# A change to a kernel

A Trainium2 kernel in raw Bass. Each change is traced through the code before it is run; then its result is given, and at the end why.

## The inputs

From the reference program:

~~~python
kernel_name = 'mk_sandwich_d2_jaxref_r8_1597f1'
~~~

The reference program's inputs, by name, type and shape:

~~~text
L0_attn_hidden_states: float32 [1, 2048, 256]
L0_attn_w_qa: float32 [192, 256]
L0_attn_q_a_ln_w: float32 [192]
L0_attn_w_qb: float32 [3072, 192]
L0_attn_w_kva: float32 [128, 256]
L0_attn_kv_a_ln_w: float32 [64]
L0_attn_w_kvb: float32 [4096, 64]
L0_attn_w_o: float32 [256, 2048]
L0_ffn_gate_weight: float32 [8, 256]
L0_ffn_gate_w: float32 [8, 176, 256]
L0_ffn_up_w: float32 [8, 176, 256]
L0_ffn_down_w: float32 [8, 256, 176]
L0_ffn_sh_gate_w: float32 [352, 256]
L0_ffn_sh_up_w: float32 [352, 256]
L0_ffn_sh_down_w: float32 [256, 352]
L1_attn_W_in: float32 [256, 256]
L1_attn_b_in: float32 [256]
L1_attn_W_gate: float32 [256, 256]
L1_attn_b_gate: float32 [256]
L1_attn_forget_lambda: float32 [256]
L1_ffn_wq_gate: int32 [704, 256]
L1_ffn_s_gate: float32 [704]
L1_ffn_wq_up: int32 [704, 256]
L1_ffn_s_up: float32 [704]
L1_ffn_wq_down: int32 [256, 704]
L1_ffn_s_down: float32 [256]
~~~

## The kernel

This version passes the check below. Parts that the changes do not touch are left out, as marked.

~~~python
from contextlib import ExitStack
import numpy as np
import concourse.bass as bass
from concourse import mybir
F32 = mybir.dt.float32
F32R = mybir.dt.float32r
BF16 = mybir.dt.bfloat16
F16 = mybir.dt.float16
I32 = mybir.dt.int32
ALU = mybir.AluOpType
ACT = mybir.ActivationFunctionType
AX = mybir.AxisListType
P = 128
T = 2048
D = 256
KD = D // P
NT = T // P
BT = 512
NB = T // BT
TPB = BT // P
H, QL, KVL, DN, DR, DV = 16, 192, 64, 128, 64, 128
DQ = KVL + DR
LAT = QL + KVL + DR
SCALE = float(DN + DR) ** -0.5
LN_EPS, RMS_EPS = 1e-5, 1e-6
MASKED = -1e30
NE, FE, FS = 8, 176, 352
# ... lines 28 to 35 left out
class Chain:
    def __init__(self, eng, sem):
        self.eng, self.sem, self.n = eng, sem, 0
    def inc(self, ins):
        self.n += 1
        ins.then_inc(self.sem, 1)
    def wait(self):
        self.eng.wait_ge(self.sem, self.n)
def f(ap):
    return ap.bitcast(F32)
def build(nc, x, w_lat, w_qn, w_qpe, w_kn, w_v, w_o, q_ln, kv_ln, cos2, sin2, gw, wg, wu, wd, sel,
          l_in, l_gate, l_b, l_lam, qg, qu, qd, sg, su, sd, out):
    with ExitStack() as whole:
        sems = {}
        def sem(name):
            if name not in sems:
                sems[name] = whole.enter_context(nc.semaphore(name))
            return sems[name]
        used = {}
        def own(name):
            used[name] = used.get(name, 0) + 1
            return f"{name}_{used[name]}"
        def sb(ctx, name, shape, dt=F32):
            return ctx.enter_context(nc.sbuf_tensor(own(name), shape, dt))
        def ps(ctx, name, shape, dt=F32):
            return ctx.enter_context(nc.psum_tensor(own(name), shape, dt))
        def phase_end():
            nums = sorted(s.num for s in sems.values())
            nc.all_engine_barrier(sems_to_clear=range(nums[0], nums[-1] + 1))
        for name in ("dma_x", "dma_w", "dma_w2", "dma_w3", "dma_out", "gp", "dv", "ac", "a1", "a2", "a3", "a4", "p1", "p2", "p3", "p4", "p5",
                     "v1", "v2", "v3", "v4", "v5", "v6", "g1", "g2", "g3", "projected", "q_copied", "roped", "q_turned", "q_hi", "q_lo",
                     "scored", "maximum", "exped", "p_turned", "p_hi", "p_lo", "valued", "o_out"):
            sem(name)
        X = sb(whole, "X", [P, NT, D])
        ident = sb(whole, "ident", [P, P])
        identb = sb(whole, "identb", [P, P], BF16)
        maskb = sb(whole, "maskb", [P, P], BF16)
        mhalf = sb(whole, "mhalf", [P, NT * 2])
        stats = sb(whole, "stats", [P, NT, 6])
        mv = sb(whole, "mv", [P, NT, 2])
        rs = sb(whole, "rs", [P, NT])
        nmr = sb(whole, "nmr", [P, NT])
        def pool_rsqrt(pool, ch, dst, src, eps, scale=1.0):
            ch.inc(pool.tensor_scalar(dst, src, scale, eps, ALU.mult, ALU.add))
            ch.wait()
            return pool.tensor_tensor(dst, dst, mhalf[:, 0:dst.shape[1]], ALU.pow)
        def add_normed(dve, ch, t, y, tmp, varied="v2", read="v5"):
            ch.inc(dve.bn_stats(stats[:, t, :], y))
            ch.wait()
            dve.bn_aggr(mv[:, t, :], stats[:, t, :]).then_inc(sem(varied), 1)
            dve.wait_ge(sem("g1"), t + 1)
            ch.inc(dve.scalar_tensor_tensor(out=nmr[:, t:t + 1], in0=mv[:, t, 0:1], scalar=-1.0, in1=rs[:, t:t + 1],
                                            op0=ALU.mult, op1=ALU.mult))
            ch.wait()
            dve.tensor_scalar(tmp, y, rs[:, t:t + 1], nmr[:, t:t + 1], ALU.mult, ALU.add).then_inc(sem(read), 1)
            dve.wait_ge(sem(read), t + 1)
            dve.tensor_tensor(X[:, t, :], X[:, t, :], tmp, ALU.add).then_inc(sem("v6"), 1)
        with ExitStack() as att:
            kT_hi = sb(att, "kT_hi", [P, T], F32R)
            kT_lo = sb(att, "kT_lo", [P, T], F32R)
            c_hi = sb(att, "c_hi", [P, NT, 66], F16)
            c_lo = sb(att, "c_lo", [P, NT, 66], F16)
            cqT0 = sb(att, "cqT0", [P, T])
            cqT1 = sb(att, "cqT1", [QL - P, T])
            Wq0 = sb(att, "Wq0", [P, (H + 1) * DQ])
            Wq1 = sb(att, "Wq1", [QL - P, (H + 1) * DQ])
            Wvo_hi = sb(att, "Wvo_hi", [P, H // 2, D], F32R)
            Wvo_lo = sb(att, "Wvo_lo", [P, H // 2, D], F32R)
            cs = sb(att, "cs", [P, NT, DR])
            sn = sb(att, "sn", [P, NT, DR])
            with ExitStack() as pre:
                wl = sb(pre, "wl", [P, KD, LAT])
                wqn = sb(pre, "wqn", [P, H, QL])
                wqp0 = sb(pre, "wqp0", [P, H, DR])
                wqp1 = sb(pre, "wqp1", [QL - P, H, DR])
                wk = sb(pre, "wk", [P, H, KVL])
                wv = sb(pre, "wv", [P, H, KVL])
                wo = sb(pre, "wo", [P, H, D])
# ... lines 114 to 131 stand in the diff
                        for g in range(4):
                            sp.dma_start(X[:, 4 * g:4 * g + 4, :], x[:, 4 * g:4 * g + 4, :]).then_inc(sem("dma_x"), 16)
                        sp.dma_start(wl[:], w_lat).then_inc(sem("dma_w"), 16)
                        sp.dma_start(cs[:], cos2).then_inc(sem("dma_w2"), 16)
                        sp.dma_start(sn[:], sin2).then_inc(sem("dma_w2"), 16)
                    @block.scalar
                    def _(act):
                        w3 = sem("dma_w3")
                        act.dma_start(kln[:], kv_ln.partition_broadcast(P)).then_inc(w3, 16)
                        act.dma_start(qln0[:], q_ln[0:P, :]).then_inc(w3, 16)
                        act.dma_start(qln1[:], q_ln[P:QL, :]).then_inc(w3, 16)
                        act.dma_start(wk[:], w_kn).then_inc(w3, 16)
                        act.dma_start(wqn[:], w_qn).then_inc(w3, 16)
                        act.dma_start(wqp0[:], w_qpe[0:P]).then_inc(w3, 16)
# ... lines 146 to 168 stand in the diff
                        pool.memset(mhalf[:], -0.5)
                        pool.memset(ident[:], 0.0)
                        ch.inc(pool.memset(identb[:], 0.0))
                        ch.inc(pool.memset(maskb[:], 0.0))
                        pool.memset(Wq0[:, H * DQ:], 0.0)
                        pool.memset(Wq1[:, H * DQ:], 0.0)
                        pool.memset(c_hi[:, :, 64:65], 1.0)
                        pool.memset(c_hi[:, :, 65:66], 0.0)
                        ch.inc(pool.memset(c_lo[:, :, 64:66], 0.0))
                        ch.wait()
                        ch.inc(pool.affine_select(out=ident[:], in_=ident[:], compare_op=ALU.not_equal, fill=1.0, base=0,
                                                  pattern=[[-1, P]], channel_multiplier=1))
                        ch.inc(pool.affine_select(out=identb[:], in_=identb[:], compare_op=ALU.not_equal, fill=1.0, base=0,
                                                  pattern=[[-1, P]], channel_multiplier=1))
                        ch.inc(pool.affine_select(out=maskb[:], in_=maskb[:], compare_op=ALU.is_ge, fill=MASKED, base=0,
                                                  pattern=[[-1, P]], channel_multiplier=1))
                        ch.wait()
                        pool.memset(rt[:], 0.0).then_inc(sem("g3"), 1)
                        def deviation(t):
# ... lines 188 to 197 stand in the diff
                            pool.tensor_tensor(rr[:, t, :], rr[:, t, :], mhalf[:, 0:2], ALU.pow).then_inc(sem("g2"), 1)
# ... lines 199 to 247 stand in the diff
                        q0 = Wq0[:, 0:H * DQ].rearrange("p (h d) -> p h d", h=H)
                        q1 = Wq1[:, 0:H * DQ].rearrange("p (h d) -> p h d", h=H)
                        dve.tensor_scalar(q0[:, :, KVL:DQ], wqp0[:], qln0[:], None, ALU.mult)
                        dve.tensor_scalar(q1[:, :, KVL:DQ], wqp1[:], qln1[:], None, ALU.mult)
                        for g in range(2):
                            dve.wait_ge(sem("p4"), g + 1)
                            h8 = slice(8 * g, 8 * g + 8)
                            dve.tensor_scalar(q0[:, h8, 0:KVL], pt[g][:].rearrange("p (h d) -> p h d", h=8), qln0[:], None, ALU.mult)
# ... lines 256 to 263 stand in the diff
                        def transposed(t):
                            if t == 0:
                                pe.wait_ge(sem("g3"), 1)
                            pe.wait_ge(sem("v2"), t + 1)
# ... lines 268 to 297 stand in the diff
                                pe.matmul(pt[g][:, j * 64:(j + 1) * 64], wqn[:, h, 0:P], wk[:, h, :], start=True, stop=True)
                                m = pe.matmul(pl[g][0:64, j * 64:(j + 1) * 64], wqn[:, h, P:QL], wk[:, h, :], start=True, stop=True)
                            m.then_inc(sem("p4"), 1)
                        for j in range(H // 2):
# ... lines 302 to 309 stand in the diff
                qs = sb(loop, "qs", [P, 4, DQ])
                qt = sb(loop, "qt", [P, 2, DR])
                qT_hi = sb(loop, "qT_hi", [P, 2, P], F32R)
                qT_lo = sb(loop, "qT_lo", [P, 2, P], F32R)
                pr = sb(loop, "pr", [P, 3, T])
                pT_hi = sb(loop, "pT_hi", [P, 4, BT], F16)
                pT_lo = sb(loop, "pT_lo", [P, 4, BT], F16)
                cmx = sb(loop, "cmx", [P, 2, 4])
                nmx = sb(loop, "nmx", [P, 4])
                rl = sb(loop, "rl", [P, 2])
                pS = [ps(loop, f"pS{b}", [P, BT]) for b in range(4)]
                pT = [ps(loop, f"pT{b}", [P, BT]) for b in range(2)]
                pO = ps(loop, "pO", [P, BT])
                pQ = ps(loop, "pQ", [P, BT])
# ... lines 324 to 327 left out
                n_chunks = first[NT]
                LEAD = first[1]
                LAG = 2
                QLEAD = 3
# ... lines 332 to 349 left out
                assert behind == n_chunks
                plan += [("values", n_chunks - LAG + k) for k in range(LAG)]
                def head(block, h, lead):
# ... lines 353 to 359 left out
                    def _(pe):
                        def project(p):
                            turned = min(p - 1, max(1, p - QLEAD + 1))
# ... lines 363 to 368 left out
                            sl = slice(t * P, (t + 1) * P)
                            ws = slice(0, DQ) if lead else bass.ds((h + p // NT) * DQ, DQ)
                            pe.matmul(pQ[:, 0:DQ], cqT0[:, sl], Wq0[:, ws], start=True, stop=False)
                            pe.matmul(pQ[:, 0:DQ], cqT1[:, sl], Wq1[:, ws], start=False, stop=True).then_inc(sem("projected"), 1)
                        def turn(p):
# ... lines 374 to 376 left out
                            pe.transpose(pQ[:, P:2 * P], qs[:, p % 4, :], ident[:]).then_inc(sem("q_turned"), 1)
                        def scores(at):
# ... lines 379 to 391 left out
                            pe.matmul(o, qT_lo[:, p % 2], kT_hi[:, ks], start=False, stop=True).then_inc(sem("scored"), 1)
# ... lines 393 to 430 left out
                    def _(act):
                        def q_out(p):
# ... lines 433 to 435 left out
                            act.activation(qs[:, p % 4], pQ[:, 0:DQ], ACT.Copy, scale=SCALE).then_inc(sem("q_copied"), 1)
                        def q_hi(p):
                            done(act, "q_turned", p)
                            act.activation(qT_hi[:, p % 2], pQ[:, P:2 * P], ACT.Copy).then_inc(sem("q_hi"), 1)
                        def exp(at):
                            p, c, n = chunk[at]
                            if c == 0:
                                done(act, "maximum", p)
                                if p >= 3:
                                    done(act, "p_turned", first[p - 2] - 1)
                            act.activation(pr[:, p % 3, c * BT:c * BT + n * P], pS[at % 4][:, 0:n * P], ACT.Exp,
                                           bias=nmx[:, p % 4:p % 4 + 1]).then_inc(sem("exped"), 1)
                        def p_hi(at):
# ... lines 449 to 452 left out
                            act.activation(pT_hi[:, at % 4, 0:n * P], pT[at % 2][:, 0:n * P], ACT.Copy).then_inc(sem("p_hi"), 1)
# ... lines 454 to 461 left out
                        exped = 0
                        scored = LEAD
                        for step, at in plan:
                            if step == "scores":
                                while exped <= at - 4:
                                    exp(exped)
                                    exped += 1
                                if at + 1 in first and at + 1 > scored:
                                    scored = at + 1
                            elif step == "turn":
                                q_hi(at)
                            elif step == "probs":
                                while exped <= at:
# ... lines 475 to 484 stand in the diff
                    def _(pool):
                        ch = Chain(pool, sem("gp"))
                        for p in range(0, 1 + QLEAD) if lead else range(1 + QLEAD, NT + 1 + QLEAD):
                            done(pool, "q_copied", p)
                            q, r, t = qs[:, p % 4, KVL:DQ], qt[:, p % 2], tile_at(p)
                            ch.inc(pool.tensor_tensor(r[:, 0:32], q[:, 32:64], sn[:, t, 0:32], ALU.mult))
                            ch.inc(pool.tensor_tensor(r[:, 32:64], q[:, 0:32], sn[:, t, 32:64], ALU.mult))
                            ch.wait()
                            ch.inc(pool.tensor_tensor(q, q, cs[:, t, :], ALU.mult))
                            ch.wait()
                            pool.tensor_tensor(q, q, r, ALU.add).then_inc(sem("roped"), 1)
                    @block.vector
                    def _(dve):
                        ch = Chain(dve, sem("dv"))
                        def q_lo(p):
                            done(dve, "q_hi", p)
                            dve.tensor_tensor(qT_lo[:, p % 2], pQ[:, P:2 * P], f(qT_hi[:, p % 2]), ALU.subtract).then_inc(sem("q_lo"), 1)
                        def maximum(at):
                            p, c, n = chunk[at]
                            n_c = tile_at(p) // 4 + 1
                            if c == 0 and p >= 4:
                                done(dve, "exped", first[p - 3] - 1)
                            done(dve, "scored", at)
                            whole_ = nmx[:, p % 4:p % 4 + 1]
                            if n_c == 1:
                                dve.tensor_reduce(whole_, pS[at % 4][:, 0:n * P], AX.X, ALU.max, negate=True).then_inc(sem("maximum"), 1)
                                return
                            ch.inc(dve.tensor_reduce(cmx[:, p % 2, c:c + 1], pS[at % 4][:, 0:n * P], AX.X, ALU.max))
                            if c == n_c - 1:
                                ch.wait()
                                dve.tensor_reduce(whole_, cmx[:, p % 2, 0:n_c], AX.X, ALU.max, negate=True).then_inc(sem("maximum"), 1)
                        def p_lo(at):
                            n = chunk[at][2]
                            done(dve, "p_hi", at)
                            dve.tensor_tensor(pT_lo[:, at % 4, 0:n * P], pT[at % 2][:, 0:n * P], pT_hi[:, at % 4, 0:n * P],
                                              ALU.subtract).then_inc(sem("p_lo"), 1)
                        def o_out(p):
                            done(dve, "valued", first[p + 1] - 1)
                            ch.inc(dve.reciprocal(rl[:, p % 2:p % 2 + 1], pO[:, KVL:KVL + 1]))
                            ch.wait()
                            dve.tensor_scalar(O[:, tile_at(p), bass.ds(h * KVL, KVL)], pO[:, 0:KVL], rl[:, p % 2:p % 2 + 1], None,
# ... lines 526 to 532 left out
                        turned = None
                        for step, at in plan:
                            if step != "values" and turned is not None:
                                p_lo(turned)
                                turned = None
# ... lines 538 to 541 left out
                            elif step == "probs":
                                turned = at
                            elif step == "values" and at + 1 in first:
                                o_out(chunk[at][0])
                            if step == "values" and turned is not None:
                                p_lo(turned)
                                turned = None
# ... lines 549 to 555 left out
            with ExitStack() as op:
# ... lines 557 to 559 left out
                pt = [[ps(op, f"po{b}{k}", [P, 512]) for k in range(2)] for b in range(2)]
                py = [ps(op, f"py{b}", [P, 512]) for b in range(2)]
                with nc.Block() as block:
                    @block.tensor
                    def _(pe):
                        def turn(t):
                            for k in range(2):
# ... lines 567 to 570 left out
                                m.then_inc(sem("p1"), 1)
                        turn(0)
                        for t in range(NT):
# ... lines 574 to 584 left out
                            m.then_inc(sem("p2"), 1)
                    @block.scalar
                    def _(act):
                        for t in range(NT):
                            for k in range(2):
                                act.wait_ge(sem("p1"), 2 * t + k + 1)
                                if t >= 2:
                                    act.wait_ge(sem("p2"), t - 1)
                                act.activation(OT_hi[:, t % 2, 4 * k:4 * k + 4], pt[t % 2][k][:].rearrange("p (j n) -> p j n", j=4),
                                               ACT.Copy).then_inc(sem("a1"), 1)
                    @block.gpsimd
                    def _(pool):
                        ch = Chain(pool, sem("gp"))
                        for t in range(NT):
                            pool.wait_ge(sem("v2"), t + 1)
                            pool_rsqrt(pool, ch, rs[:, t:t + 1], mv[:, t, 1:2], LN_EPS).then_inc(sem("g1"), 1)
                    @block.vector
                    def _(dve):
                        ch = Chain(dve, sem("dv"))
                        def split(t):
                            for k in range(2):
                                dve.wait_ge(sem("a1"), 2 * t + k + 1)
                                dve.tensor_tensor(OT_lo[:, t % 2, 4 * k:4 * k + 4], pt[t % 2][k][:].rearrange("p (j n) -> p j n", j=4),
                                                  f(OT_hi[:, t % 2, 4 * k:4 * k + 4]), ALU.subtract).then_inc(sem("v1"), 1)
                        split(0)
                        for t in range(NT):
                            if t + 1 < NT:
                                split(t + 1)
                            dve.wait_ge(sem("p2"), t + 1)
                            add_normed(dve, ch, t, py[t % 2][:, 0:D], tmp[:, t % 2])
                phase_end()
        def turned_norm(xT_hi, xT_lo):
            with ExitStack() as c:
                xn = sb(c, "xn", [P, 4, D])
                pt = [ps(c, f"pt{b}", [P, 512]) for b in range(4)]
                with nc.Block() as block:
                    @block.vector
                    def _(dve):
                        ch = Chain(dve, sem("dv"))
                        def centred(t):
                            dve.wait_ge(sem("g1"), t + 1)
                            if t >= 4:
                                dve.wait_ge(sem("p1"), t - 3)
                            dve.tensor_scalar(xn[:, t % 4, :], X[:, t, :], mv[:, t, 0:1], rs[:, t:t + 1],
                                              ALU.subtract, ALU.mult).then_inc(sem("v2"), 1)
                        def low(t):
                            dve.wait_ge(sem("a1"), t + 1)
                            sl = slice(t * P, (t + 1) * P)
                            dve.tensor_tensor(xT_lo[:, :, sl], pt[t % 4][:, 0:D].rearrange("p (k n) -> p k n", k=KD),
                                              f(xT_hi[:, :, sl]), ALU.subtract).then_inc(sem("v3"), 1)
                        for t in range(NT + 4):
                            if t < NT:
                                ch.inc(dve.bn_stats(stats[:, t, :], X[:, t, :]))
                                ch.wait()
                                dve.bn_aggr(mv[:, t, :], stats[:, t, :]).then_inc(sem("v1"), 1)
# ... lines 640 to 644 left out
                    def _(pool):
                        ch = Chain(pool, sem("gp"))
                        for t in range(NT):
                            pool.wait_ge(sem("v1"), t + 1)
                            pool_rsqrt(pool, ch, rs[:, t:t + 1], mv[:, t, 1:2], LN_EPS).then_inc(sem("g1"), 1)
                    @block.tensor
                    def _(pe):
                        for t in range(NT):
                            pe.wait_ge(sem("v2"), t + 1)
                            if t >= 4:
                                pe.wait_ge(sem("v3"), t - 3)
                            for k in range(KD):
                                m = pe.transpose(pt[t % 4][:, k * P:(k + 1) * P], xn[:, t % 4, k * P:(k + 1) * P], ident[:])
                            m.then_inc(sem("p1"), 1)
                    @block.scalar
                    def _(act):
                        for t in range(NT):
                            act.wait_ge(sem("p1"), t + 1)
                            act.activation(xT_hi[:, :, t * P:(t + 1) * P], pt[t % 4][:, 0:D].rearrange("p (k n) -> p k n", k=KD),
                                           ACT.Copy).then_inc(sem("a1"), 1)
                phase_end()
        def split_weights(parts):
            with ExitStack() as c:
                width = 1760
                raw = sb(c, "raw", [P, 2, width])
                with nc.Block() as block:
                    @block.sync
                    def _(sp):
                        for n, (src, hi, lo) in enumerate(parts):
                            if n >= 2:
                                sp.wait_ge(sem("v1"), n - 1)
# ... lines 676 to 679 left out
                            sp.dma_start(dst, src).then_inc(sem("dma_w" if n % 2 == 0 else "dma_w2"), 16)
                    @block.scalar
                    def _(act):
                        for n, (src, hi, lo) in enumerate(parts):
# ... lines 684 to 688 left out
                            act.activation(hi, r, ACT.Copy).then_inc(sem("a1"), 1)
                    @block.vector
                    def _(dve):
                        for n, (src, hi, lo) in enumerate(parts):
                            dve.wait_ge(sem("a1"), n + 1)
# ... lines 694 to 697 left out
                            dve.tensor_tensor(lo, r, f(hi), ALU.subtract).then_inc(sem("v1"), 1)
                phase_end()
        def gated_ffn(xT, wg_, wu_, wd_, n_m, rows, n_routed=0, selb=None, wT=None, g_scale=None, u_scale=None, store=False):
            with ExitStack() as c:
# ... lines 702 to 711 left out
                N = NB * n_m
# ... lines 713 to 716 left out
                with nc.Block() as block:
                    @block.tensor
                    def _(pe):
                        def up(n):
# ... lines 721 to 723 left out
                            if n >= 2:
                                pe.wait_ge(sem("a1"), n - 1)
# ... lines 726 to 736 left out
                            mm.then_inc(sem("p1"), 1)
                        def down(n):
                            tb, m = divmod(n, n_m)
                            b, r = n % 2, rows[m]
                            pe.wait_ge(sem("a2"), n + 1)
                            pe.wait_ge(sem("v3"), n + 1)
                            if m == 0 and tb:
                                pe.wait_ge(sem("a3"), 2 * tb)
# ... lines 745 to 750 left out
                            mm.then_inc(sem("p2"), 1)
# ... lines 752 to 758 left out
                    def _(act):
                        def silu(n):
                            b, m = n % 2, n % n_m
                            r = rows[m]
                            act.wait_ge(sem("p1"), n + 1)
# ... lines 764 to 766 left out
                            act.activation(sgb[0:r, b], pG[b][0:r, :], ACT.Silu, **kw).then_inc(sem("a1"), 1)
                        silu(0)
                        for n in range(N):
# ... lines 770 to 775 left out
                            if n >= 3:
                                act.wait_ge(sem("p2"), n - 2)
                            act.activation(h_hi[0:r, n % 3], hb[0:r, b], ACT.Copy).then_inc(sem("a2"), 1)
                            if n + 1 < N:
                                silu(n + 1)
                            if m == n_m - 1:
                                act.wait_ge(sem("p2"), n + 1)
                                if tb:
                                    act.wait_ge(sem("v5"), TPB * tb)
                                for k in range(2):
                                    act.activation(y[:, 2 * k:2 * k + 2, :], pY[k][:], ACT.Copy).then_inc(sem("a3"), 1)
                    @block.gpsimd
                    def _(pool):
                        ch = Chain(pool, sem("gp"))
                        for t in range(NT):
                            pool.wait_ge(sem("v4"), t + 1)
# ... lines 792 to 794 left out
                        ch = Chain(dve, sem("dv"))
# ... lines 796 to 798 left out
                            dve.wait_ge(sem("a1"), n + 1)
                            if n >= 2:
                                dve.wait_ge(sem("a2"), n - 1)
                                dve.wait_ge(sem("v3"), n - 1)
# ... lines 803 to 811 left out
                            dve.wait_ge(sem("a3"), 2 * tb + 2)
# ... lines 813 to 818 left out
                            dve.wait_ge(sem("a2"), n + 1)
                            if n >= 3:
                                dve.wait_ge(sem("p2"), n - 2)
                            dve.tensor_tensor(h_lo[0:r, n % 3], hb[0:r, b], f(h_hi[0:r, n % 3]), ALU.subtract).then_inc(sem("v3"), 1)
# ... lines 823 to 836 left out
        with ExitStack() as moe:
# ... lines 838 to 851 left out
            with ExitStack() as c:
                self32 = sb(c, "self32", [3 * NE, FR])
                lgT = sb(c, "lgT", [NE, T])
                L = sb(c, "L", [P, NT, NE])
# ... lines 856 to 870 left out
                        sp.wait_ge(sem("gp"), 1)
# ... lines 872 to 874 left out
                        pool.memset(gwr[:], 0.0).then_inc(sem("gp"), 1)
                        pool.memset(tri[:], 1.0).then_inc(sem("gp"), 1)
                        pool.wait_ge(sem("gp"), 2)
# ... lines 878 to 884 left out
                        act.activation(gw_[0][:], gwr[:], ACT.Copy).then_inc(sem("a1"), 1)
                        for tb in range(NB):
                            act.wait_ge(sem("p1"), tb + 1)
                            act.activation(lgT[:, tb * BT:(tb + 1) * BT], pg[tb % 2][0:NE, :], ACT.Copy).then_inc(sem("a2"), 1)
                        act.wait_ge(sem("v2"), 1)
                        act.activation(S[:], S[:], ACT.Exp).then_inc(sem("a3"), 1)
                        for b in range(2):
                            act.wait_ge(sem("p3"), b + 1)
                            act.activation(wT[:, b * 1024:(b + 1) * 1024], pw[b][0:3 * NE, :], ACT.Copy).then_inc(sem("a4"), 1)
# ... lines 894 to 898 left out
                                pe.wait_ge(sem("a2"), tb - 1)
# ... lines 900 to 904 left out
                            mm.then_inc(sem("p1"), 1)
                        pe.wait_ge(sem("a2"), NB)
                        for t in range(NT):
                            mm = pe.transpose(pr_[:, t * NE:(t + 1) * NE], lgT[:, t * P:(t + 1) * P], ident[0:NE, 0:NE])
                        mm.then_inc(sem("p2"), 1)
                        pe.wait_ge(sem("v3"), 1)
# ... lines 911 to 913 left out
                            mm.then_inc(sem("p3"), 1)
                    @block.vector
                    def _(dve):
                        ch = Chain(dve, sem("dv"))
# ... lines 918 to 932 left out
                        dve.wait_ge(sem("a1"), 1)
                        dve.tensor_tensor(gw_[1][:], gwr[:], f(gw_[0][:]), ALU.subtract).then_inc(sem("v1"), 1)
                        dve.wait_ge(sem("p2"), 1)
# ... lines 936 to 938 left out
                        dve.wait_ge(sem("a3"), 1)
# ... lines 940 to 955 left out
                        dve.tensor_copy(w3[:, :, 2 * NE:3 * NE], M[:]).then_inc(sem("v3"), 1)
# ... lines 957 to 967 left out
                be = sb(c, "be", [P, KD, T])
# ... lines 969 to 986 left out
                                pe.wait_ge(sem("a1"), n - 3)
# ... lines 988 to 994 left out
                            mm.then_inc(sem("p1"), 1)
# ... lines 996 to 1002 left out
                            mm.then_inc(sem("p2"), 1)
# ... lines 1004 to 1006 left out
                        act.wait_ge(sem("v3"), 1)
                        act.activation(z[:, 0, :], z[:, 1, :], ACT.Exp, scale=-1.0).then_inc(sem("a2"), 1)
                        for n, (tb, e, w) in enumerate(gates):
                            act.wait_ge(sem("p1"), n + 1)
                            dst = (si, al)[w][:, e, tb * BT:(tb + 1) * BT]
                            act.activation(dst, pg[n % 4][:], ACT.Sigmoid, bias=lb[:, w, e:e + 1]).then_inc(sem("a1"), 1)
                        act.wait_ge(sem("v3"), 2)
                        act.wait_ge(sem("a1"), len(gates))
                        for e in range(KD):
                            act.activation(al[:, e, :], al[:, e, :], ACT.Exp, scale=z[:, 5, e:e + 1]).then_inc(sem("a3"), 1)
                        for e in range(KD):
                            act.wait_ge(sem("v1"), e + 1)
                            act.activation(be[:, e, :], be[:, e, :], ACT.Sqrt, bias=eps[:]).then_inc(sem("a4"), 1)
# ... lines 1020 to 1022 left out
                        ch = Chain(pool, sem("gp"))
                        for t in range(NT):
                            pool.wait_ge(sem("v4"), t + 1)
# ... lines 1026 to 1028 left out
                        ch = Chain(dve, sem("dv"))
# ... lines 1030 to 1034 left out
                        dve.tensor_tensor(z[:, 1, :], z[:, 1, :], lam[:], ALU.max).then_inc(sem("v3"), 1)
                        dve.wait_ge(sem("a2"), 1)
# ... lines 1037 to 1048 left out
                                                 op0=ALU.mult, op1=ALU.add).then_inc(sem("v3"), 1)
                        for e in range(KD):
                            step(dve.tensor_tensor(xs[:, e, :], f(xT[0][:, e, :]), f(xT[1][:, e, :]), ALU.add))
                        dve.wait_ge(sem("a1"), len(gates))
# ... lines 1053 to 1055 left out
                            dve.wait_ge(sem("a3"), e + 1)
# ... lines 1057 to 1061 left out
                            dve.wait_ge(sem("a4"), e + 1)
# ... lines 1063 to 1065 left out
                            dve.wait_ge(sem("p2"), t + 1)
# ... lines 1067 to 1096 left out
                            dve.wait_ge(sem("a1"), k + 1)
# ... lines 1098 to 1102 left out
                            act.activation(w[0][:], w32[k][:], ACT.Copy).then_inc(sem("a1"), 1)
# ... lines 1104 to 1158 left out
~~~

## The check

Each version is built for the chip and then run in the instruction-level simulator with its race detector on. The run must end, and the outputs must be finite and agree with the reference within bounds. A version can fail by a data race, a semaphore race, a deadlock, NaN or inf, wrong values, a read of memory that it has not written, or a refusal by the build. The simulator fills memory that was never written with NaN and refuses most reads of bytes that still belong to an earlier tile. The race detector takes semaphore waits and drains, with what follows from them, as order. Queue order serves between TensorE's matmuls and transposes, except in the row-tile case below; on another engine it does not order a compute instruction's write after an earlier compute instruction's read, whatever the distance. It also counts as data races, when nothing orders them, two engines on one PSUM bank and 32-partition quadrant, reads included; two matmuls from different row tiles of one tiling mode into one bank and quadrant; and two Pool instructions in which different Q7 cores both read or both write the same 16 partitions, the cores being counted from each operand's start partition. A wait on an engine's compute instruction covers its earlier compute instructions. Most reads of SBUF or PSUM bytes last written under another tensor's name are refused, padding included.

## Change 1, to the kernel above

~~~diff
--- before.py
+++ after.py
@@ -114,18 +114,17 @@
                 qln0 = sb(pre, "qln0", [P, 1])
                 qln1 = sb(pre, "qln1", [QL - P, 1])
                 kln = sb(pre, "kln", [P, KVL])
-                xn = sb(pre, "xn", [P, 2, D])
-                xnT = sb(pre, "xnT", [P, 2, KD, P])
-                lat = sb(pre, "lat", [P, 2, LAT])
-                latn = sb(pre, "latn", [P, 2, LAT])
-                junk = sb(pre, "junk", [P, QL])
+                xn = sb(pre, "xn", [P, 3, D])
+                xnT = sb(pre, "xnT", [P, 3, KD, P])
+                kpe = sb(pre, "kpe", [P, 3, 2, DR])
+                latn = sb(pre, "latn", [P, 3, LAT])
+                junk = sb(pre, "junk", [P, 2, QL])
                 ss = sb(pre, "ss", [P, NT, 2])
                 rr = sb(pre, "rr", [P, NT, 2])
-                rt = sb(pre, "rt", [P, 2, DR])
+                rt = sb(pre, "rt", [P, 3, DR])
                 pt = [ps(pre, f"pt{b}", [P, 512]) for b in range(2)]
-                pl = [ps(pre, f"pl{b}", [P, 512]) for b in range(2)]
-                pk = [ps(pre, f"pk{b}", [P, 512]) for b in range(2)]
-                pa = [ps(pre, f"pa{b}", [P, 512]) for b in range(2)]
+                pl = [ps(pre, f"pl{b}", [P, 512]) for b in range(3)]
+                pk = [ps(pre, f"pk{b}", [P, 512]) for b in range(3)]
                 with nc.Block() as block:
                     @block.sync
                     def _(sp):
@@ -146,23 +145,31 @@
                         act.dma_start(wqp1[:], w_qpe[P:QL]).then_inc(w3, 16)
                         act.dma_start(wv[:], w_v).then_inc(w3, 16)
                         act.dma_start(wo[:], w_o).then_inc(w3, 16)
-                        for t in range(NT):
-                            b = t % 2
-                            act.wait_ge(sem("p1"), t + 1)
-                            if t >= 2:
-                                act.wait_ge(sem("p2"), t - 1)
-                            act.activation(xnT[:, b], pt[b][:, 0:D].rearrange("p (k n) -> p k n", k=KD), ACT.Copy).then_inc(sem("a1"), 1)
-                            act.wait_ge(sem("p2"), t + 1)
-                            if t:
-                                act.wait_ge(sem("a2"), t)
-                            act.activation(junk[:], pl[b][:, 0:QL], ACT.Square, accum_out=ss[:, t, 0:1]).then_inc(sem("ac"), 1)
-                            act.wait_ge(sem("ac"), t + 1)
-                            act.activation(junk[:, 0:KVL], pl[b][:, QL:QL + KVL], ACT.Square,
-                                           accum_out=ss[:, t, 1:2]).then_inc(sem("a2"), 1)
+                        for t in range(NT + 3):
+                            if t < NT:
+                                act.wait_ge(sem("p1"), t + 1)
+                                if t >= 3:
+                                    act.wait_ge(sem("p2"), t - 2)
+                                act.activation(xnT[:, t % 3], pt[t % 2][:, 0:D].rearrange("p (k n) -> p k n", k=KD), ACT.Copy).then_inc(sem("a1"), 1)
+                            if 1 <= t < NT + 1:
+                                u = t - 1
+                                act.wait_ge(sem("p2"), u + 1)
+                                if u:
+                                    act.wait_ge(sem("a2"), 2 * u)
+                                act.activation(junk[:, 0], pl[u % 3][:, 0:QL], ACT.Square, accum_out=ss[:, u, 0:1]).then_inc(sem("a2"), 1)
+                                act.activation(junk[:, 1, 0:KVL], pl[u % 3][:, QL:QL + KVL], ACT.Square,
+                                               accum_out=ss[:, u, 1:2]).then_inc(sem("a2"), 1)
+                            if t >= 3:
+                                u = t - 3
+                                sl = slice(u * P, (u + 1) * P)
+                                act.wait_ge(sem("p3"), u + 1)
+                                act.activation(kT_hi[:, sl], pk[u % 3][:, 2 * P:3 * P], ACT.Copy).then_inc(sem("a4"), 1)
+                                act.activation(cqT0[:, sl], pk[u % 3][:, 0:P], ACT.Copy).then_inc(sem("a4"), 1)
+                                act.activation(cqT1[:, sl], pk[u % 3][0:64, P:2 * P], ACT.Copy).then_inc(sem("a4"), 1)
                         for j in range(H // 2):
                             act.wait_ge(sem("p5"), j + 1)
-                            act.activation(Wvo_hi[0:64, j], pa[j % 2][0:64, 0:D], ACT.Copy).then_inc(sem("a3"), 1)
-                            act.activation(Wvo_hi[64:128, j], pa[j % 2][64:128, D:2 * D], ACT.Copy).then_inc(sem("a3"), 1)
+                            act.activation(Wvo_hi[0:64, j], pk[j % 2][0:64, 0:D], ACT.Copy).then_inc(sem("a3"), 1)
+                            act.activation(Wvo_hi[64:128, j], pk[j % 2][64:128, D:2 * D], ACT.Copy).then_inc(sem("a3"), 1)
                     @block.gpsimd
                     def _(pool):
                         ch = Chain(pool, sem("gp"))
@@ -188,10 +195,11 @@
                             pool.wait_ge(sem("v1"), t + 1)
                             pool_rsqrt(pool, ch, rs[:, t:t + 1], mv[:, t, 1:2], LN_EPS).then_inc(sem("g1"), 1)
                         deviation(0)
-                        for t in range(NT):
-                            if t + 1 < NT:
-                                deviation(t + 1)
-                            pool.wait_ge(sem("a2"), t + 1)
+                        deviation(1)
+                        for t in range(NT):
+                            if t + 2 < NT:
+                                deviation(t + 2)
+                            pool.wait_ge(sem("a2"), 2 * t + 2)
                             ch.inc(pool.tensor_scalar(rr[:, t, 0:1], ss[:, t, 0:1], 1.0 / QL, RMS_EPS, ALU.mult, ALU.add))
                             ch.inc(pool.tensor_scalar(rr[:, t, 1:2], ss[:, t, 1:2], 1.0 / KVL, RMS_EPS, ALU.mult, ALU.add))
                             ch.wait()
@@ -199,49 +207,59 @@
                     @block.vector
                     def _(dve):
                         ch = Chain(dve, sem("dv"))
-                        def normed(t):
-                            dve.wait_ge(sem("dma_x"), 64)
+                        def variance(t):
+                            if t % 4 == 0:
+                                dve.wait_ge(sem("dma_x"), 4 * (t + 4))
                             ch.inc(dve.bn_stats(stats[:, t, :], X[:, t, :]))
                             ch.wait()
                             dve.bn_aggr(mv[:, t, :], stats[:, t, :]).then_inc(sem("v1"), 1)
+                        def normed(t):
                             dve.wait_ge(sem("g1"), t + 1)
-                            if t >= 2:
-                                dve.wait_ge(sem("p1"), t - 1)
-                            dve.tensor_scalar(xn[:, t % 2, :], X[:, t, :], mv[:, t, 0:1], rs[:, t:t + 1],
+                            if t >= 3:
+                                dve.wait_ge(sem("p1"), t - 2)
+                            dve.tensor_scalar(xn[:, t % 3, :], X[:, t, :], mv[:, t, 0:1], rs[:, t:t + 1],
                                               ALU.subtract, ALU.mult).then_inc(sem("v2"), 1)
-                        normed(0)
-                        for t in range(NT):
-                            b = t % 2
-                            if t + 1 < NT:
-                                normed(t + 1)
+                        def rope(t):
                             if t == 0:
                                 dve.wait_ge(sem("dma_w2"), 32)
+                                dve.wait_ge(sem("g3"), 1)
+                            dve.wait_ge(sem("p2"), t + 1)
+                            dve.wait_ge(sem("a2"), 2 * t + 2)
+                            kp, r = kpe[:, t % 3], rt[:, t % 3]
+                            ch.inc(dve.tensor_copy(kp[:, 0], pl[t % 3][:, QL + KVL:LAT]))
+                            ch.wait()
+                            dve.tensor_tensor(r[:, 0:32], kp[:, 0, 32:64], sn[:, t, 0:32], ALU.mult).then_inc(sem("dv"), 1)
+                            dve.tensor_tensor(r[:, 32:64], kp[:, 0, 0:32], sn[:, t, 32:64], ALU.mult).then_inc(sem("dv"), 1)
+                            dve.tensor_tensor(kp[:, 1], kp[:, 0], cs[:, t, :], ALU.mult).then_inc(sem("dv"), 1)
+                            ch.n += 3
+                        def latents(t):
                             dve.wait_ge(sem("g2"), t + 1)
-                            if t >= 2:
-                                dve.wait_ge(sem("p3"), t - 1)
-                            L, N = pl[b], latn[:, b]
-                            dve.tensor_scalar(N[:, 0:QL], L[:, 0:QL], rr[:, t, 0:1], None, ALU.mult)
-                            dve.tensor_scalar(N[:, QL:QL + KVL], L[:, QL:QL + KVL], rr[:, t, 1:2], None, ALU.mult)
-                            ch.inc(dve.tensor_copy(lat[:, b, 0:DR], L[:, QL + KVL:LAT]))
+                            if t >= 3:
+                                dve.wait_ge(sem("p3"), t - 2)
                             ch.wait()
-                            r, kp = rt[:, b], lat[:, b, 0:DR]
-                            if t == 0:
-                                dve.wait_ge(sem("g3"), 1)
-                            dve.tensor_tensor(r[:, 0:32], kp[:, 32:64], sn[:, t, 0:32], ALU.mult)
-                            ch.inc(dve.tensor_tensor(r[:, 32:64], kp[:, 0:32], sn[:, t, 32:64], ALU.mult))
-                            ch.inc(dve.tensor_tensor(lat[:, b, DR:2 * DR], kp, cs[:, t, :], ALU.mult))
-                            dve.tensor_copy(c_hi[:, t, 0:KVL], N[:, QL:QL + KVL]).then_inc(sem("dv"), 1)
-                            ch.n += 1
+                            L, N = pl[t % 3], latn[:, t % 3]
+                            ch.inc(dve.tensor_scalar(N[:, QL:QL + KVL], L[:, QL:QL + KVL], rr[:, t, 1:2], None, ALU.mult))
+                            dve.tensor_tensor(N[:, QL + KVL:LAT], kpe[:, t % 3, 1], rt[:, t % 3], ALU.add)
+                            dve.tensor_scalar(N[:, 0:QL], L[:, 0:QL], rr[:, t, 0:1], None, ALU.mult).then_inc(sem("v3"), 1)
                             ch.wait()
-                            dve.tensor_tensor(N[:, QL + KVL:LAT], lat[:, b, DR:2 * DR], r, ALU.add).then_inc(sem("v3"), 1)
+                            ch.inc(dve.tensor_copy(c_hi[:, t, 0:KVL], N[:, QL:QL + KVL]))
+                            ch.wait()
                             ch.inc(dve.tensor_tensor(c_lo[:, t, 0:KVL], N[:, QL:QL + KVL], c_hi[:, t, 0:KVL], ALU.subtract))
-                            dve.wait_ge(sem("p3"), t + 1)
+                        def low(t):
+                            dve.wait_ge(sem("a4"), 3 * t + 3)
                             sl = slice(t * P, (t + 1) * P)
-                            dve.tensor_copy(cqT0[:, sl], pk[b][:, 0:P]).then_inc(sem("v4"), 1)
-                            dve.tensor_copy(cqT1[:, sl], pk[b][0:64, P:2 * P]).then_inc(sem("v4"), 1)
-                            ch.inc(dve.tensor_copy(kT_hi[:, sl], pk[b][:, 2 * P:3 * P]))
-                            ch.wait()
-                            dve.tensor_tensor(kT_lo[:, sl], pk[b][:, 2 * P:3 * P], f(kT_hi[:, sl]), ALU.subtract).then_inc(sem("v4"), 1)
+                            dve.tensor_tensor(kT_lo[:, sl], pk[t % 3][:, 2 * P:3 * P], f(kT_hi[:, sl]), ALU.subtract).then_inc(sem("v4"), 1)
+                        for t in range(-2, NT + 4):
+                            if 0 <= t + 2 < NT:
+                                variance(t + 2)
+                            if 0 <= t + 1 < NT:
+                                normed(t + 1)
+                            if 1 <= t < NT + 1:
+                                rope(t - 1)
+                            if 2 <= t < NT + 2:
+                                latents(t - 2)
+                            if t >= 4:
+                                low(t - 4)
                         dve.wait_ge(sem("dma_w3"), 16 * 9)
                         for w in (wk, wv):
                             dve.tensor_tensor(w[:], w[:], kln[:].unsqueeze(1).to_broadcast([P, H, KVL]), ALU.mult).then_inc(sem("v5"), 1)
@@ -256,8 +274,8 @@
                             dve.tensor_scalar(q1[:, h8, 0:KVL], pl[g][0:64, :].rearrange("p (h d) -> p h d", h=8), qln1[:], None, ALU.mult)
                         for j in range(H // 2):
                             dve.wait_ge(sem("a3"), 2 * j + 2)
-                            dve.tensor_tensor(Wvo_lo[0:64, j], pa[j % 2][0:64, 0:D], f(Wvo_hi[0:64, j]), ALU.subtract)
-                            dve.tensor_tensor(Wvo_lo[64:128, j], pa[j % 2][64:128, D:2 * D], f(Wvo_hi[64:128, j]),
+                            dve.tensor_tensor(Wvo_lo[0:64, j], pk[j % 2][0:64, 0:D], f(Wvo_hi[0:64, j]), ALU.subtract)
+                            dve.tensor_tensor(Wvo_lo[64:128, j], pk[j % 2][64:128, D:2 * D], f(Wvo_hi[64:128, j]),
                                               ALU.subtract).then_inc(sem("v6"), 1)
                     @block.tensor
                     def _(pe):
@@ -268,30 +286,34 @@
                             if t >= 2:
                                 pe.wait_ge(sem("a1"), t - 1)
                             for k in range(KD):
-                                m = pe.transpose(pt[t % 2][:, k * P:(k + 1) * P], xn[:, t % 2, k * P:(k + 1) * P], ident[:])
+                                m = pe.transpose(pt[t % 2][:, k * P:(k + 1) * P], xn[:, t % 3, k * P:(k + 1) * P], ident[:])
                             m.then_inc(sem("p1"), 1)
-                        transposed(0)
-                        pe.wait_ge(sem("dma_w"), 16)
-                        for t in range(NT):
-                            b = t % 2
-                            if t + 1 < NT:
-                                transposed(t + 1)
+                        def latents(t):
                             pe.wait_ge(sem("a1"), t + 1)
-                            if t >= 2:
-                                pe.wait_ge(sem("v3"), t - 1)
-                                pe.wait_ge(sem("a2"), t - 1)
+                            if t >= 3:
+                                pe.wait_ge(sem("v3"), t - 2)
                             for k in range(KD):
-                                m = pe.matmul(pl[b][:, 0:LAT], xnT[:, b, k, :], wl[:, k, :], start=(k == 0), stop=(k == KD - 1))
+                                m = pe.matmul(pl[t % 3][:, 0:LAT], xnT[:, t % 3, k, :], wl[:, k, :], start=(k == 0), stop=(k == KD - 1))
                             m.then_inc(sem("p2"), 1)
+                        def turned(t):
                             pe.wait_ge(sem("v3"), t + 1)
-                            if t >= 2:
-                                pe.wait_ge(sem("v4"), 3 * (t - 1))
-                            N = latn[:, b]
-                            pe.transpose(pk[b][:, 0:P], N[:, 0:P], ident[:])
-                            pe.transpose(pk[b][0:64, P:2 * P], N[:, P:QL], ident[:])
-                            pe.transpose(pk[b][:, 2 * P:3 * P], N[:, QL:LAT], ident[:]).then_inc(sem("p3"), 1)
+                            if t >= 3:
+                                pe.wait_ge(sem("v4"), t - 2)
+                            N, o = latn[:, t % 3], pk[t % 3]
+                            pe.transpose(o[:, 0:P], N[:, 0:P], ident[:])
+                            pe.transpose(o[0:64, P:2 * P], N[:, P:QL], ident[:])
+                            pe.transpose(o[:, 2 * P:3 * P], N[:, QL:LAT], ident[:]).then_inc(sem("p3"), 1)
+                        for t in range(NT + 3):
+                            if t < NT:
+                                transposed(t)
+                            if t == 1:
+                                pe.wait_ge(sem("dma_w"), 16)
+                            if 1 <= t < NT + 1:
+                                latents(t - 1)
+                            if t >= 3:
+                                turned(t - 3)
                         pe.wait_ge(sem("v5"), 2)
-                        pe.wait_ge(sem("v4"), 3 * NT)
+                        pe.wait_ge(sem("v4"), NT)
                         for g in range(2):
                             for j in range(8):
                                 h = 8 * g + j
@@ -302,8 +324,8 @@
                             if j >= 2:
                                 pe.wait_ge(sem("v6"), j - 1)
                             pair = wv[:, 2 * j:2 * j + 2, :]
-                            pe.matmul(pa[j % 2][:, 0:D], pair, wo[:, 2 * j, :], start=True, stop=True)
-                            pe.matmul(pa[j % 2][:, D:2 * D], pair, wo[:, 2 * j + 1, :], start=True, stop=True).then_inc(sem("p5"), 1)
+                            pe.matmul(pk[j % 2][:, 0:D], pair, wo[:, 2 * j, :], start=True, stop=True)
+                            pe.matmul(pk[j % 2][:, D:2 * D], pair, wo[:, 2 * j + 1, :], start=True, stop=True).then_inc(sem("p5"), 1)
                 phase_end()
             O = sb(att, "O", [P, NT, H * KVL])
             with ExitStack() as loop:
@@ -475,10 +497,9 @@
                                     exp(exped)
                                     exped += 1
                                 p_hi(at)
-                                for _ in range(1):
-                                    if exped < min(scored, n_chunks):
-                                        exp(exped)
-                                        exped += 1
+                                if exped < min(scored, n_chunks):
+                                    exp(exped)
+                                    exped += 1
                             elif step == "project":
                                 q_out(at)
                     @block.gpsimd
~~~

### Trace

1. The hunks in order.
- Buffers: `xn`, `xnT`, `latn`, `rt` go from 2 to 3 slots, `lat` becomes `kpe [P,3,2,DR]`, `junk` gets 2 rows, `pl` and `pk` get 3 banks each, `pa` goes.
- ScalarE: a skewed loop over `NT + 3`; `a2` now counts two per tile, `ac` is dropped, `a4` counts three per tile for `kT_hi`, `cqT0`, `cqT1`.
- GpSimd: `deviation` runs two tiles ahead; the wait on `a2` becomes `2 * t + 2`.
- VectorE: split into `variance`, `normed`, `rope`, `latents`, `low`. The `dma_x` wait goes from 64 once per tile to `4 * (t + 4)` at every fourth tile; `v4` counts one per tile.
- VectorE and TensorE tail: `pa` becomes `pk`.
- TensorE: `transposed(t)`, `latents(t-1)`, `turned(t-3)` in one skewed loop.
- Exp loop: `for _ in range(1)` is unrolled, the same meaning.

2. Space. PSUM is 2 + 3 + 3 = 8 banks, each `[P, 512]` fp32 = 2 KiB, as before (2+2+2+2). SBUF growth per partition: `xn` +1024, `xnT` +1024, `lat`→`kpe` 2560→1536, `latn` +1280, `junk` +768, `rt` +256, in all about 3.3 KB. The printed tensors come to roughly 157 KiB, well below 208 KiB. This closes.

3. ScalarE squares. Does dropping `ac` leave an overlap? The first writes `junk[:, 0]` and `ss[:, u, 0:1]`, the second `junk[:, 1, 0:KVL]` and `ss[:, u, 1:2]`: disjoint. Tile u rewrites `junk` after `wait_ge(sem("a2"), 2 * u)`, which is both squares of tile u-1. Closed.

4. The `xnT`, `pt` and `xn` rings. ScalarE writes `xnT[:, t % 3]` after `p2 >= t - 2`, so the matmul of t-3 has read it. `transposed(t)` writes `pt[t % 2]` after `a1 >= t - 1`, so the copy of t-2 has ended. `normed(t)` rewrites `xn[:, t % 3]` after `p1 >= t - 2`, so the transpose of t-3 has ended. All three close at t = 3, 8 and 15 alike.

5. `pl` banks. TensorE writes `pl[t % 3]` after `v3 >= t - 2`. The `v3` increment is on the last VectorE read of that bank (`N[:, 0:QL]`) for tile t-3, and covers the earlier ones. ScalarE's squares end before it through `a2`, `g2`. Do ScalarE and VectorE read one `pl` bank together? `rope(t)` waits `a2 >= 2 * t + 2`, both squares of t, so no.

6. `pk` banks. `turned(t)` waits `v4 >= t - 2`, one per `low`. `low(t)` waits `a4 >= 3 * t + 3`, which is all three ScalarE copies of tile t, so ScalarE and VectorE do not meet there. In the tail TensorE waits `v4 >= NT`, the last `low`, before writing `pk[0]`; from j = 2 it waits `v6 >= j - 1`. `pk[j % 2][:, D:2 * D]` ends at 512, in bounds. ScalarE writing `kT_hi` as F32R from PSUM is legal: the Trainium skill lets ScalarE read PSUM and write SBUF.

7. `kpe`, `rt` and `latn` on VectorE. In `rope`, the copy is incremented and awaited before its three readers; those raise `dv` three times and `ch.n += 3` matches. `latents` does `ch.wait()` before the add reads `kpe[:, t % 3, 1]` and `rt`. Rewriting `kpe` at t+3 after the add, which carries no `dv` increment: the following `c_hi` copy is incremented and awaited, and that wait covers the add. `latn` is rewritten after `p3 >= t - 2`; the `c_lo` subtract that also reads it has its `dv` count covered by later `ch.wait()` calls. `rt` is first written by Pool's memset, and `rope(0)` waits `g3`. Closed.

8. Deadlock. TensorE trip t needs `v2 >= t + 1` (VectorE trip t-1), `a1 >= t` (ScalarE trip t-1), and `v3 >= t - 2` (VectorE trip t-1's `latents(t-3)`). VectorE trip t-1 needs `p2 >= t - 1` and `a2` from TensorE and ScalarE trips t-1, and `g1 >= t + 1`. Pool's `deviation(t)` comes in its trip t-2, behind its trip t-3, whose `a2` count comes from ScalarE trip t-2. `v1 >= t + 1` comes from VectorE trip t-2. Every edge points to an earlier trip or an earlier place. First trips: VectorE -2 does `variance(0)`, -1 does `variance(1)`, `normed(0)`. Last: `low(15)` at trip 19 needs `a4 >= 48`, from ScalarE trip 18, from `turned(15)` at TensorE trip 18. No cycle.

9. The load of `X`. The producer is `for g in range(4): sp.dma_start(X[:, 4 * g:4 * g + 4, :], ...).then_inc(sem("dma_x"), 16)`, with no wait between the four on the printed lines: all four are in flight on one semaphore. The new consumer waits `4 * (t + 4)`: 16 at t = 0, 32 at t = 4, 48 at t = 8, 64 at t = 12. Does 16 identify group 0? The Trainium skill's DMA page says each DMA's engines finish independently, completion is not FIFO per issuing engine, and that where two DMAs in flight share a semaphore, a wait on an intermediate total can pass before the earlier one has fully landed. So `dma_x >= 16` can be met by a mixture of the groups' increments, while `X[:, 0, :]` is still being written. By the counts alone, the same holds for 32 and 48; only 64 is unambiguous.

10. Does anything else order the reads? `bn_stats(stats[:, t, :], X[:, t, :])` for t = 0 is the first VectorE work, and no other printed wait precedes it. The later `dma_w` and `dma_w2` waits are on other transfers and other engines or come after. The old code waited 64 in every `normed`, so had no such partial wait. The four DMAs issuing in order on SP gives no completion order. The suspicion stands: a wait that different increments can meet, and behind it an unordered read of `X`.

11. Weighing. The ring and PSUM changes hold; the dependency order has no cycle; space and operands are legal. The one fault is the partial wait on a semaphore shared by four in-flight DMAs, present at the first VectorE wait (16 of 64). It shows as a semaphore race ahead of the data race on `X` it would permit. The remaining doubt is whether the detector takes DMAs of one queue as ordered, which nothing in the check grants. The forecast is a failure by a semaphore race on `dma_x`.

Verdict before the run: it fails with a semaphore race (chance of passing: 14 in 100).

### Result

The version failed with a semaphore race.

~~~text
SemaphoreRace: DVE (I-436) waits for semaphore $100 dma_x >= 16, which can be met by SP (I-52) (incremented it to 16) and also by SP (I-55) (incremented it to 64): on hardware the wait may pass after either.
~~~

## Trying a fix

Step 9 found it: I-436 is VectorE's `dma_x` wait for 16 at t = 0, and I-52 and I-55, the first and likely fourth `X` loads, can each meet it. The waits for 32 and 48 too ask for only part of the four loads' total. Each group gets its own semaphore; waiting for 64 would undo the early start.

~~~diff
--- before.py
+++ after.py
@@ -63,5 +63,6 @@
             nums = sorted(s.num for s in sems.values())
             nc.all_engine_barrier(sems_to_clear=range(nums[0], nums[-1] + 1))
-        for name in ("dma_x", "dma_w", "dma_w2", "dma_w3", "dma_out", "gp", "dv", "ac", "a1", "a2", "a3", "a4", "p1", "p2", "p3", "p4", "p5",
+        for name in ("dma_x", "dma_x0", "dma_x1", "dma_x2", "dma_x3",
+                     "dma_w", "dma_w2", "dma_w3", "dma_out", "gp", "dv", "ac", "a1", "a2", "a3", "a4", "p1", "p2", "p3", "p4", "p5",
                      "v1", "v2", "v3", "v4", "v5", "v6", "g1", "g2", "g3", "projected", "q_copied", "roped", "q_turned", "q_hi", "q_lo",
                      "scored", "maximum", "exped", "p_turned", "p_hi", "p_lo", "valued", "o_out"):
@@ -130,5 +131,5 @@
                     def _(sp):
                         for g in range(4):
-                            sp.dma_start(X[:, 4 * g:4 * g + 4, :], x[:, 4 * g:4 * g + 4, :]).then_inc(sem("dma_x"), 16)
+                            sp.dma_start(X[:, 4 * g:4 * g + 4, :], x[:, 4 * g:4 * g + 4, :]).then_inc(sem(f"dma_x{g}"), 16)
                         sp.dma_start(wl[:], w_lat).then_inc(sem("dma_w"), 16)
                         sp.dma_start(cs[:], cos2).then_inc(sem("dma_w2"), 16)
@@ -210,5 +211,5 @@
                         def variance(t):
                             if t % 4 == 0:
-                                dve.wait_ge(sem("dma_x"), 4 * (t + 4))
+                                dve.wait_ge(sem(f"dma_x{t // 4}"), 16)
                             ch.inc(dve.bn_stats(stats[:, t, :], X[:, t, :]))
                             ch.wait()
~~~

Each semaphore now has one DMA, so 16 can only mean that its four tiles of `X` have landed. The wait in `variance` runs at t = 0, 4, 8 and 12, which selects groups 0 to 3, and `phase_end` clears the added names. The list grows by four semaphores. The remaining risks are a use of `dma_x` in left-out lines, whose name stays declared, and a race hidden behind the first message; the recounted rings make that unlikely. Chance of passing: 88 in 100.

The patched version passed the check.

The run confirms that one semaphore per load cures the fault, and that nothing behind the first message fails in the simulator; the patched version was not run on a chip. The early start stays: `variance(0)` waits only for its own group of four tiles. Nothing of the change is given up, and no order beyond that is added. `dma_x` stays declared with no printed use. The printed lines show no other place to mend.

## Why change 1 failed

The deciding rule is on the Trainium skill's DMA page: a DMA's engines finish independently, and DMAs in flight on one semaphore can fill each other's count, so only the full total of all of them is certain. The version before the change shared the semaphore too, but waited for 64, which needs all four loads.

A chip could be harmed too: `bn_stats` could read `X` before group 0 has landed, and that page reports stale reads of this kind on trn2 (not run for this kernel).

The trace in hindsight. The forecast of a semaphore race on `dma_x` was right. Step 9 decided it, and step 10 holds: no other wait orders the read. Step 2 is slightly off: "roughly 157 KiB" recounts to 159,112 bytes, about 155.4 KiB, for the printed tensors, which changes nothing. The result settles step 11's doubt for these loads: at this wait the checker does not take SP queue order as the order of their increments. The patched version keeps the skewed loops, rings and `pk` reuse, so its pass supports steps 3 to 8 in the simulator.

To carry over. When a wait asks for only part of what the DMAs on one semaphore will add, check that every increment it does not count is ordered after the wait, or after the increments that it does count. Otherwise give the loads that are awaited separately their own semaphores.
